# A change to a kernel

A Trainium2 kernel in raw Bass. Each change is traced through the code before it is run; then its result is given, and at the end why.

## The inputs

From the reference program:

~~~python
kernel_name = 'mk_seq_preln_d1_jaxref_r2_b5c8cb'
~~~

The reference program's inputs, by name, type and shape:

~~~text
L0_attn_x: float32 [4, 2048, 512]
L0_attn_conv_w: float32 [512, 1, 4]
L0_attn_conv_b: float32 [512]
L0_attn_Win: float32 [512, 80]
L0_attn_b_in: float32 [80]
L0_attn_Wout: float32 [16, 512]
L0_attn_b_out: float32 [512]
L0_attn_A_log: float32 [16]
L0_ffn_w_router: float32 [512, 64]
L0_ffn_b_router: float32 [64]
L0_ffn_we_gate: float32 [64, 512, 256]
L0_ffn_we_up: float32 [64, 512, 256]
L0_ffn_we_down: float32 [64, 256, 512]
L0_ffn_ws_gate: float32 [512, 256]
L0_ffn_ws_up: float32 [512, 256]
L0_ffn_ws_down: float32 [256, 512]
~~~

## The kernel

This version passes the check below. Parts that the changes do not touch are left out, as marked.

~~~python
from contextlib import ExitStack
import concourse.bass as bass
from concourse import mybir
ALU = mybir.AluOpType
ACT = mybir.ActivationFunctionType
AX = mybir.AxisListType
F32 = mybir.dt.float32
F32R = mybir.dt.float32r
BF16 = mybir.dt.bfloat16
I32 = mybir.dt.int32
U32 = mybir.dt.uint32
P = 128
B, L, D = 4, 2048, 512
T = B * L
DC = D // P
N_STATE, TAPS = 16, 4
PROJ = 3 * N_STATE
E, F, TOPK = 64, 256, 8
# ... lines 19 to 22 left out
LN_EPS = 1e-5
A_EPS = 1e-4
ROW = D + E
NB = T // P
TILES = T * TOPK // P + E
TABLE = (TILES // P + 1) * P
SUB = 4
# ... lines 30 to 35 stand in the diff
    if not isinstance(count, int) or count > 0:
        eng.wait_ge(sem, count)
def peeled(eng, n, body):
    body(0)
    with eng.Fori(1, n - 1) as i:
        body(i)
# ... lines 42 to 58 stand in the diff
        R = B * N_STATE
        block = ctx.enter_context(nc.Block())
        @block.gpsimd
        def _(pool):
            nc.gpsimd.memset(k.bias_raw[:], 0.0).then_inc(cleared, 1)
            nc.gpsimd.memset(k.ident[:], 0.0).then_inc(cleared, 1)
            nc.gpsimd.memset(k.tri[:], 1.0).then_inc(cleared, 1)
# ... lines 66 to 68 left out
            nc.gpsimd.iota(ahead_i[:], [[1, NB]], base=0, channel_multiplier=-1).then_inc(made, 1)
            nc.gpsimd.iota(left_i[:], [[0, P]], base=NB, channel_multiplier=-1).then_inc(made, 1)
            nc.gpsimd.iota(slot_i[:], [[1, P]], base=0, channel_multiplier=0).then_inc(made, 1)
            nc.gpsimd.iota(block_i[:], [[0, 1]], base=0, channel_multiplier=1).then_inc(made, 1)
            nc.gpsimd.iota(row_i[:], [[1, TABLE]], base=0, channel_multiplier=0).then_inc(made, 1)
            nc.gpsimd.iota(rank_i[:], [[P, TABLE]], base=0, channel_multiplier=1).then_inc(made, 1)
            nc.gpsimd.iota(k.tile_i[:], [[P, TILES // P + 1]], base=0, channel_multiplier=1).then_inc(made, 1)
            pool.wait_ge(cleared, 4)
            nc.gpsimd.affine_select(out=k.ident[:], in_=k.ident[:], compare_op=ALU.not_equal, fill=1.0,
                                    base=0, pattern=[[-1, P]], channel_multiplier=1).then_inc(made, 1)
            for tri in (k.tri, k.neg_tri):
                nc.gpsimd.affine_select(out=tri[:], in_=tri[:], compare_op=ALU.is_ge, fill=0.0,
                                        base=0, pattern=[[1, P]], channel_multiplier=-1).then_inc(made, 1)
        @block.vector
        def _(dve):
            nc.vector.memset(k.zeros[:], 0.0).then_inc(dve_made, 1)
# ... lines 85 to 92 stand in the diff
            nc.vector.tensor_copy(k.tile_f[:], k.tile_i[:])
            nc.vector.tensor_copy(block_f[:], block_i[:])
            dve.drain()
            nc.vector.tensor_scalar(k.last_weight[:, P - 1:P], k.rank_row[:, 0:1], 1.0, None, ALU.add)
            nc.vector.tensor_copy(k.ahead[:], ahead[:])
            nc.vector.tensor_scalar(k.is_ahead[:], ahead[:], 1.0, None, ALU.min)
            nc.vector.tensor_scalar(block_i[:], block_i[:], SUB - 1, None, ALU.bitwise_and)
            nc.vector.tensor_scalar(is_first[:], block_f[:], 0.0, float((SUB - 1) * L - P), ALU.is_equal, ALU.mult)
            dve.drain()
            nc.vector.tensor_copy(in_group[:], block_i[:])
            dve.drain()
            nc.vector.tensor_scalar(step[:], in_group[:], 0.0, float(P - SUB * L), ALU.is_equal, ALU.mult)
            dve.drain()
# ... lines 106 to 112 stand in the diff
            for b in range(B):
                for at in (0, R):
                    sp.dma_start(k.wout_raw[at + N_STATE * b:at + N_STATE * (b + 1), b, :], k.Wout).then_inc(k.wout_loaded, 16)
            sp.wait_ge(cleared, 1)
            for at in (R, R + 32):
                for b in range(B):
                    sp.dma_start(k.bias_raw[at:at + 1, b, :], k.b_out.unsqueeze(0)).then_inc(k.wout_loaded, 16)
            sp.dma_start(k.router_bias[:], k.b_router.partition_broadcast(P)).then_inc(k.wout_loaded, 16)
            sp.dma_start(k.rows[T:T + P, :], k.zeros[:]).then_inc(k.zeros_stored, 16)
            sp.dma_start(k.out[T:T + P, :], k.zeros[:, 0:D]).then_inc(k.zeros_stored, 16)
def ssm_inputs(nc, k):
    QT = 4
    QL = L // QT
    HB = 64
    with ExitStack() as ctx:
        def sb(name, shape, dt=F32):
            return ctx.enter_context(nc.sbuf_tensor(name, shape, dt))
        def ps(name, shape, dt=F32):
            return ctx.enter_context(nc.psum_tensor(name, shape, dt))
        def sem(name):
            return ctx.enter_context(nc.semaphore("a_" + name))
# ... lines 134 to 149 left out
        turned = [ps(f"a_turned{i}", [P, DC, P]) for i in range(4)]
        product = [ps(f"a_product{i}", [P, QL]) for i in range(2)]
        bias_ps = ps("a_bias_ps", [P, 1])
# ... lines 153 to 173 left out
        def _(sp):
# ... lines 175 to 178 left out
            for j in range(2):
                sp.dma_start(b_pair[0:N_STATE, j:j + 1], k.b_in[0:N_STATE].unsqueeze(1)).then_inc(w_loaded, 16)
# ... lines 181 to 237 left out
        def _(pe):
# ... lines 239 to 241 left out
            for c in range(DC):
                last = nc.tensor.matmul(bias_ps[0:PROJ, :], win48[:, c, :], conv_b[:, c:c + 1],
                                        start=(c == 0), stop=(c == DC - 1))
            last.then_inc(bias_summed, 1)
            def turn(b, q):
                for s in range(SUB):
# ... lines 248 to 250 left out
                    for c in range(DC):
                        last = nc.tensor.transpose(turned[s][:, c, :], xn[:, s, c * P:(c + 1) * P], k.ident[:])
                    last.then_inc(turned_done, 1)
            def project(b, q):
                pe.wait_ge(xnT_ready, NT * b + min(SUB * (q + 1) + 1, NT) + SUB)
                pe.wait_ge(proj_ready, QT * b + q + 1)
                for pair in range(2):
                    for c in range(DC):
                        at = QL * q + 2 * pair
                        last = nc.tensor.matmul(product[q % 2][:], wtap[:, pair, c, :], xnT[:, c, at:at + QL],
                                                start=(pair == 0 and c == 0), stop=(pair == 1 and c == DC - 1))
                last.then_inc(product_done, 1)
# ... lines 263 to 269 left out
        def _(act):
            for j, w in enumerate((k.ws_gate, k.ws_up)):
# ... lines 272 to 279 left out
            def keep_turned(b, q):
                act.wait_ge(product_done, QT * b + min(q + 2, QT))
                for s in range(SUB):
                    i = NT * b + SUB * q + s
                    act.wait_ge(turned_done, i + 1 + SUB)
                    at = 1 + P * (SUB * q + s)
                    nc.scalar.activation(xnT[:, :, at:at + P], turned[s][:], ACT.Identity).then_inc(xnT_ready, 1)
            def keep_product(b, q):
                act.wait_ge(product_done, QT * b + q + 1 + QT)
                if q == 0:
                    after(act, proj_stored, 96 * b)
                nc.scalar.activation(proj[:, QL * q:QL * (q + 1)], product[q % 2][:], ACT.Identity,
                                     bias=bias[:]).then_inc(proj_ready, 1)
            def batch(b):
# ... lines 294 to 301 left out
                for j in range(3):
                    for half in range(2):
                        at = HB * half + N_STATE * j
                        act.dma_start(k.proj[half, j, b], proj[at:at + N_STATE, half:L + half]).then_inc(proj_stored, 16)
            peeled(act, B, batch)
def scan_states(nc, k):
    R = B * N_STATE
    H = L // 2
    with ExitStack() as ctx:
        def sb(name, shape, dt=F32):
            return ctx.enter_context(nc.sbuf_tensor("s_" + name, shape, dt))
        def sem(name):
            return ctx.enter_context(nc.semaphore("s_" + name))
# ... lines 315 to 346 left out
        def _(sp):
            for at in range(0, P, N_STATE):
                sp.dma_start(a_log[at:at + N_STATE, :], k.A_log.unsqueeze(1)).then_inc(a_loaded, 16)
            def load(j, half, sem):
                rows = k.proj[half, j].rearrange("b n l -> (b n) l")
                for late in range(2):
                    sp.dma_start(part[R * late:R * late + R, j, half, :],
                                 rows[:, H * late:H * late + H]).then_inc(sem, 16)
# ... lines 355 to 402 left out
        def _(v):
# ... lines 404 to 461 left out
            for late in range(2):
                cols = slice(H * late, H * late + H)
# ... lines 464 to 466 left out
def token_tiles(nc, k):
    G = L // P
    with ExitStack() as ctx:
        def sb(name, shape, dt=F32):
            return ctx.enter_context(nc.sbuf_tensor("t_" + name, shape, dt))
        def ps(name, shape, dt=F32):
            return ctx.enter_context(nc.psum_tensor("t_" + name, shape, dt))
        def sem(name):
            return ctx.enter_context(nc.semaphore("t_" + name))
# ... lines 476 to 510 left out
        g_open = sb("g_open", [P, SUB, GROUPS])
        masked = sb("masked", [P, SUB, E])
        top = sb("top", [P, SUB, TOPK])
        struck = sb("struck", [P, SUB, E])
        chosen = sb("chosen", [P, 2, SUB, E], BF16)
        picked = sb("picked", [P, SUB, E])
        partial = sb("partial", [P, SUB, E // 2])
# ... lines 518 to 524 stand in the diff
        ps_h = ps("ps_h", [P, FC, P])
        ps_gu = [ps(f"ps_gu{i}", [P, 2, F]) for i in range(2)]
        ps_o = ps("ps_o", [P, D])
        ps_count = ps("ps_count", [E, SUB, P])
        first_y = (ps_y[:], ps_o[:], ps_gu[0][:].rearrange("p j f -> p (j f)"), ps_gu[1][:].rearrange("p j f -> p (j f)"))
        x_loaded = [sem(f"x_loaded{i}") for i in range(SUB)]
        chs_ready = sem("chs_ready")
# ... lines 532 to 559 left out
        ranks_loaded = sem("ranks_loaded")
        block = ctx.enter_context(nc.Block())
        rows = k.rows[0:T, :].rearrange("(b j p) d -> b j p d", j=G, p=P)
        out = k.out[0:T, :].rearrange("(b j p) d -> b j p d", j=G, p=P)
        def walk(eng, step):
            def pair(n, first, last):
                for half in range(2):
                    g = 2 * n + half
                    behind = half if first else 2
                    ahead = 1 - half if last else 2
                    for s in range(SUB):
                        step(g, half, s, behind, ahead)
# ... lines 572 to 577 left out
        def _(sp):
# ... lines 579 to 581 left out
            def store_xn(g, half, s):
                sp.wait_ge(normed, SUB * g + s + 1)
                sp.dma_start(rows[s, g, :, 0:D], xn[:, half, s, :]).then_inc(xn_stored[half], 16)
            def store_weights(g):
                sp.wait_ge(weights_ready, g + 1)
                for s in range(SUB):
                    sp.dma_start(rows[s, g, :, D:ROW], weights[:, s, :]).then_inc(weights_stored, 16)
            def store_counts(g, half):
                sp.wait_ge(counts_kept, g + 1)
# ... lines 591 to 597 stand in the diff
            def step(g, half, s, behind, ahead):
                if ahead >= 2:
                    load_x(g + 2, s)
                if ahead >= 1 and s >= 2:
                    for t in (2 * s - 4, 2 * s - 3):
                        store_xn(g + 1, 1 - half, t)
                if s >= 2:
# ... lines 605 to 616 left out
            walk(sp, step)
# ... lines 618 to 622 left out
            for half, g in enumerate((G - 2, G - 1)):
                store_counts(g, half)
            for half in range(2):
                sp.wait_ge(counts_stored[half], 16 * G // 2)
            load_ranks(SUB * (G - 2), NB)
            for g in (G - 2, G - 1):
                store_weights(g)
            for s in range(SUB):
                sp.wait_ge(out_stored[s], 16 * G)
# ... lines 632 to 638 stand in the diff
                pool.wait_ge(var_ready, g + 1)
                after(pool, normed, SUB * g)
                nc.gpsimd.tensor_tensor(rstd[:], var_eps[:], k.nhalf[:], ALU.pow).then_inc(rstd_ready, 1)
            def weigh(g, half):
                pool.wait_ge(chosen_ready, g + 1)
                after(pool, weights_ready, g)
                nc.gpsimd.tensor_tensor(picked[:], scores[:, half], chosen[:, half], ALU.mult)
# ... lines 646 to 658 left out
                after(pool, weights_stored, 16 * SUB * g)
                nc.gpsimd.tensor_tensor(weights[:], picked[:], total[:].unsqueeze(2).to_broadcast([P, SUB, E]),
                                        ALU.mult).then_inc(weights_ready, 1)
            def step(g, half, s, behind, ahead):
                if s == 1 and ahead >= 1:
# ... lines 664 to 669 left out
            walk(pool, step)
            weigh(G - 1, 1)
        @block.tensor
        def _(pe):
# ... lines 674 to 689 left out
            def turn_x(g, half, s):
# ... lines 691 to 694 left out
                for c in range(DC):
                    last = nc.tensor.transpose(ps_x[:, c, :], chunks[:, c, :], k.ident[:])
                last.then_inc(xt_done, 1)
            def gate_up(g, s, turned):
# ... lines 699 to 701 left out
                for j, (x, w) in enumerate(((xT_high, k.w_gu_high), (xT_high, k.w_gu_low), (xT_low, k.w_gu_high))):
# ... lines 703 to 706 left out
                    for c in range(DC):
                        last = nc.tensor.matmul(ps_gu[s % 2][:], x[:, s % 2, c, :], w[:, :, c, :],
                                                start=(j == 0 and c == 0), stop=(j == 2 and c == DC - 1))
                last.then_inc(gu_done, 1)
            def route(g, s):
# ... lines 712 to 714 left out
                for c in range(DC):
                    last = nc.tensor.matmul(ps_r[:, s, :], xT[:, s % 2, c, :],
                                            k.w_r[:, c, :], start=(c == 0), stop=(c == DC - 1))
                last.then_inc(r_done, 1)
            def down(g, s):
# ... lines 720 to 722 left out
                for j, (x, w) in enumerate(((hT_high, k.w_down_high), (hT_high, k.w_down_low), (hT_low, k.w_down_high))):
                    if x is hT_low:
                        pe.wait_ge(hT_low_ready, i + 2)
                    for c in range(FC):
                        last = nc.tensor.matmul(ps_o[:], x[:, s % 2, c, :], w[:, c, :],
                                                start=(j == 0 and c == 0), stop=(j == 2 and c == FC - 1))
                last.then_inc(o_done, 1)
            def turn_h(g, s):
# ... lines 731 to 734 left out
                for c in range(FC):
                    last = nc.tensor.transpose(ps_h[:, c, :], chunks[:, c, :], k.ident[:])
                last.then_inc(ht_done, 1)
            def count(g, half):
                pe.wait_ge(chosen_ready, g + 1)
                after(pe, counts_kept, g)
                for s in range(SUB):
# ... lines 742 to 747 left out
                    last = nc.tensor.matmul(ps_count[:, s, :], chosen[:, half, s, :], k.tri[:], start=True,
                                            stop=previous is None)
                    if previous is not None:
                        last = nc.tensor.matmul(ps_count[:, s, :], previous, k.neg_tri[:], start=False, stop=True)
                last.then_inc(counted, 1)
            def step(g, half, s, behind, ahead):
                if s < 2 and ahead >= 1:
# ... lines 755 to 757 left out
                elif ahead >= 1:
# ... lines 759 to 763 left out
                if s < 2 and ahead >= 1:
# ... lines 765 to 782 left out
            walk(pe, step)
# ... lines 784 to 787 left out
        def _(act):
# ... lines 789 to 792 left out
            def copy_states(g, half):
                after(act, y_done, SUB * (g - 1))
                nc.scalar.copy(chs[:, half], k.states[:, :, bass.ds(P * g, P)].bitcast(F32)).then_inc(chs_ready, 1)
            def normalize(g, half, s):
                if s == 0:
                    act.wait_ge(shift_ready, g + 1)
                    after(act, xn_stored[half], 8 * SUB * (g - half))
# ... lines 800 to 813 left out
            def score(g, half, s):
                i = SUB * g + s
                act.wait_ge(r_done, i + 1)
                if s == 0:
                    after(act, weights_ready, g - 1)
# ... lines 819 to 824 left out
            def keep_counts(g, half):
                act.wait_ge(counted, g + 1)
                after(act, counts_stored[half], 8 * (g - half))
                nc.scalar.copy(counts[:, half], ps_count[:]).then_inc(counts_kept, 1)
            def step(g, half, s, behind, ahead):
                if s == 1 and behind >= 2:
                    keep_counts(g - 2, half)
                if s == 1 and ahead >= 2:
                    copy_states(g + 2, half)
                if s >= 2 and ahead >= 1:
# ... lines 835 to 838 left out
                elif ahead >= 1:
# ... lines 840 to 847 left out
                elif ahead >= 1:
# ... lines 849 to 857 left out
            walk(act, step)
# ... lines 859 to 862 left out
        def _(v):
# ... lines 864 to 908 left out
            def finish(g, half, s):
                i = SUB * g + s
                v.wait_ge(o_done, i + 3)
                after(v, out_stored[s], 16 * g)
                nc.vector.tensor_tensor(y_out[:, s, :], x1[:, half, s, :], ps_o[:], ALU.add).then_inc(out_made, 1)
            def group_scores(g, half):
                v.wait_ge(scored, SUB * (g + 1) + SUB)
                nc.vector.tensor_tensor(biased[:], scores[:, half], k.router_bias[:].unsqueeze(1).to_broadcast(
# ... lines 917 to 936 left out
            def open_groups():
# ... lines 938 to 941 left out
                fourth = gsorted[:, :, TOP_GROUPS - 1:TOP_GROUPS].to_broadcast([P, SUB, GROUPS])
# ... lines 943 to 951 left out
                nc.vector.scalar_tensor_tensor(out=g_tied[:], in0=g_rank[:], scalar=float(TOP_GROUPS), in1=g_tied[:],
# ... lines 953 to 955 left out
            def choose(g, half):
                v.drain()
                nc.vector.tensor_tensor(
                    masked[:].rearrange("p s (g e) -> p (s g) e", e=GSIZE),
                    biased[:].rearrange("p s (g e) -> p (s g) e", e=GSIZE),
                    g_open[:].rearrange("p s g -> p (s g)").unsqueeze(2).to_broadcast([P, SUB * GROUPS, GSIZE]),
# ... lines 962 to 969 left out
                after(v, counted, g)
                after(v, weights_ready, g - 1)
                nc.vector.tensor_tensor(chosen[:, half], struck[:], masked[:], ALU.not_equal).then_inc(chosen_ready, 1)
            def step(g, half, s, behind, ahead):
                if s < 2 and ahead >= 1:
# ... lines 975 to 981 left out
                if s < 2 and ahead >= 1:
                    residual(g + 1, 1 - half, 2 * s + 1)
                    spread(g + 1, 1 - half, (2 * s, 2 * s + 1))
                if s == 1 and ahead >= 1:
                    variance()
                if s == 2 and ahead >= 1:
# ... lines 988 to 990 left out
                elif ahead >= 1:
# ... lines 992 to 1010 left out
            walk(v, step)
# ... lines 1012 to 1017 left out
def tile_table(nc, k):
    Q = TILES // P + 1
    with ExitStack() as ctx:
        def sb(name, shape, dt=F32):
            return ctx.enter_context(nc.sbuf_tensor("q_" + name, shape, dt))
        ones = sb("ones", [P, E])
        begun_i = sb("begun_i", [P, E], I32)
        tiles = sb("tiles", [P, E])
        used = sb("used", [P, E])
        upto = sb("upto", [P, E])
        last = sb("last", [P, 1])
        this = sb("this", [P, Q])
        before = sb("before", [P, Q])
# ... lines 1031 to 1033 left out
        first = sb("first", [P, Q])
        order_i = sb("order_i", [P, Q], I32)
        place_i = sb("place_i", [P, Q], I32)
# ... lines 1037 to 1041 left out
        order_of = sb("order_of", [P, E])
        two_before = sb("two_before", [P, Q])
        freed = sb("freed", [P, Q])
        reused = sb("reused", [P, Q])
        table = sb("table", [P, Q, 3], I32)
        ends = sb("ends", [E, 1])
        begins = sb("begins", [E, 1])
# ... lines 1049 to 1062 stand in the diff
        totalled = ctx.enter_context(nc.semaphore("q_totalled"))
        upto_made = ctx.enter_context(nc.semaphore("q_upto_made"))
        upto_turned = ctx.enter_context(nc.semaphore("q_upto_turned"))
        of_tile_made = ctx.enter_context(nc.semaphore("q_of_tile_made"))
        begins_made = ctx.enter_context(nc.semaphore("q_begins_made"))
        spread_out = ctx.enter_context(nc.semaphore("q_spread_out"))
        block = ctx.enter_context(nc.Block())
        @block.vector
        def _(v):
            nc.vector.memset(ones[:], 1.0)
            v.wait_ge(totalled, 1)
            nc.vector.tensor_scalar(begun_i[:], ps_total[:], float(P - 1), None, ALU.add)
# ... lines 1075 to 1083 left out
            nc.vector.tensor_scalar(last[:], upto[:, E - 1:E], -1.0, None, ALU.add)
            nc.vector.tensor_scalar(before[:], k.tile_f[:], -1.0, None, ALU.add)
            v.drain()
            nc.vector.tensor_scalar(this[:], k.tile_f[:], last[:], None, ALU.min)
            nc.vector.tensor_scalar(before[:], before[:], last[:], None, ALU.min)
            nc.vector.tensor_scalar(alive[:], k.tile_f[:], last[:], None, ALU.is_le)
            nc.vector.tensor_scalar(this_row[:], k.tile_row[0:E, :], last[0:E, :], None, ALU.min)
            v.wait_ge(upto_turned, 1)
            nc.vector.tensor_copy(ends[:], ps_turned[:, 0, 0:1])
            v.drain()
            nc.vector.tensor_tensor(begins[:], ends[:], ps_turned[:, 1, 0:1], ALU.subtract)
            v.drain()
            nc.vector.tensor_scalar(of_tile[:], this_row[:], begins[:], None, ALU.is_ge)
            nc.vector.tensor_scalar(begins[:], begins[:], float(P), None, ALU.mult)
            v.drain()
            nc.vector.scalar_tensor_tensor(out=of_tile[:], in0=this_row[:], scalar=ends[:], in1=of_tile[:],
# ... lines 1100 to 1106 stand in the diff
                for j, (tile, what, of) in enumerate(((this, expert, ones), (this, order, used),
                                                      (before, order_before, used), (this, first, tiles))):
                    nc.vector.scalar_tensor_tensor(out=scrap[:, 4 * q + j, :], in0=upto[:], scalar=tile[:, q:q + 1],
                                                   in1=of[:], op0=ALU.is_le, op1=ALU.mult, accum_out=what[:, q:q + 1])
            nc.vector.tensor_tensor(order_of[:], order_of[:], used[:], ALU.subtract)
            v.drain()
# ... lines 1113 to 1123 left out
            nc.vector.tensor_tensor(first[:], first[:], k.tile_f[:], ALU.subtract)
            nc.vector.tensor_scalar(place_i[:], order_i[:], WSLOTS - 1, None, ALU.bitwise_and)
            nc.vector.tensor_tensor(new[:], order_before[:], before[:], ALU.max)
            v.drain()
            nc.vector.tensor_tensor(first[:], first[:], alive[:], ALU.mult)
            nc.vector.tensor_copy(place[:], place_i[:])
            nc.vector.scalar_tensor_tensor(out=new[:], in0=expert[:], scalar=2.0, in1=new[:], op0=ALU.mult, op1=ALU.add)
            v.drain()
            nc.vector.scalar_tensor_tensor(out=table[:, :, 0], in0=new[:], scalar=float(WSLOTS), in1=place[:],
                                           op0=ALU.mult, op1=ALU.add)
            nc.vector.scalar_tensor_tensor(out=table[:, :, 1], in0=first[:], scalar=1.0, in1=k.tile_f[:],
                                           op0=ALU.add, op1=ALU.add)
            nc.vector.scalar_tensor_tensor(out=table[:, :, 2], in0=freed[:], scalar=1.0, in1=reused[:],
                                           op0=ALU.add, op1=ALU.add)
# ... lines 1138 to 1159 stand in the diff
        @block.sync
        def _(sp):
            sp.wait_ge(made, 1)
            sp.dma_start(k.table.rearrange("(q p) f -> p q f", p=P), table[:]).then_inc(stored, 16)
            sp.wait_ge(stored, 16)
            sp.dma_start(k.tiles[:], k.table.rearrange("t f -> (t f)").unsqueeze(0)).then_inc(stored, 16)
            sp.wait_ge(stored, 32)
def expert_tiles(nc, k):
# ... lines 1168 to 1171 left out
    with ExitStack() as ctx:
        def sb(name, shape, dt=F32):
            return ctx.enter_context(nc.sbuf_tensor("e_" + name, shape, dt))
        def ps(name, shape, dt=F32):
            return ctx.enter_context(nc.psum_tensor("e_" + name, shape, dt))
        def sem(name):
            return ctx.enter_context(nc.semaphore("e_" + name))
# ... lines 1179 to 1181 left out
        w_high = sb("w_high", [P, WSLOTS, W], F32R)
        w_low = sb("w_low", [P, WSLOTS, W], F32R)
        x_ids = sb("x_ids", [P, UNROLL], U32)
        y_ids = sb("y_ids", [P, UNROLL], U32)
        x = sb("x", [P, XS, ROW])
        weight = sb("weight", [P, SHORT])
        xT_high = sb("xT_high", [P, 2, DC, P], F32R)
        xT_low = sb("xT_low", [P, 2, DC, P], F32R)
        silu = sb("silu", [P, 2, F])
        h = sb("h", [P, 2, F])
# ... lines 1192 to 1198 stand in the diff
        tile_ids = sb("tile_ids", [P, TABLE])
        ps_x = ps("ps_x", [P, DC, P])
        ps_gu = [ps(f"ps_gu{i}", [P, 2, F]) for i in range(2)]
        ps_h = ps("ps_h", [P, FC, P])
        ps_find = [ps(f"ps_find{i}", [P, 2, P + 2]) for i in range(2)]
        ps_y = [ps(f"ps_y{i}", [P, D]) for i in range(2)]
        w_loaded = [sem(f"w_loaded{i}") for i in range(WS)]
# ... lines 1206 to 1217 left out
        PARTS = (slice(0, DOWN), slice(DOWN, W))
# ... lines 1219 to 1232 left out
        def walk(eng, step):
            for s in range(UNROLL):
                step(s, s)
            with eng.Fori(1, TILES // UNROLL - 1) as n:
                for s in range(UNROLL):
                    step(UNROLL * n + s, s)
            for s in range(UNROLL):
                step(TILES - UNROLL + s, s)
        def short_walk(eng, step):
            for i in range(UNROLL):
                step(i, i % SHORT, lambda ahead, i=i: (i + ahead) % UNROLL)
            with eng.Fori(UNROLL // SHORT, (TILES - UNROLL) // SHORT) as n:
                even = eng.snap((n & 1) * SHORT, min_val=0, max_val=SHORT)
                odd = eng.snap(SHORT - even, min_val=0, max_val=SHORT)
                for s in range(SHORT):
                    step(SHORT * n + s, s,
                         lambda ahead, s=s: ((even, odd)[(s + ahead) // SHORT % 2] + (s + ahead) % SHORT))
            for i in range(TILES - UNROLL, TILES):
                step(i, i % SHORT, lambda ahead, i=i: (i + ahead) % UNROLL)
        def exists(i):
            return not isinstance(i, int) or 0 <= i < TILES
        def entry(eng, i, field, most):
            return eng.value_load(k.tiles[0:1, bass.ds(3 * i + field, 1)], min_val=min(field, 1),
                                  max_val=most)
        class Words:
            def __init__(self, eng):
                self.eng, self.held = eng, [None] * UNROLL
            def load(self, i, s):
                if exists(i):
                    word = entry(self.eng, i, 0, 2 * WSLOTS * E - 1)
                    self.held[s % UNROLL] = [self.eng.snap(word & (WSLOTS - 1)), word]
            def place(self, s):
                return self.held[s][0]
            def is_new(self, s):
                return (self.held[s][1] & WSLOTS) > 0
            def expert(self, s):
                return self.held[s][1] // (2 * WSLOTS)
        def split_weights(eng, words, s, move):
            half = eng.snap(words.place(s) & 1)
# ... lines 1272 to 1274 left out
        def _(sp):
            words = Words(sp)
            def load_weights(i, s):
                words.load(i, s)
                e = sp.snap(words.expert(s), min_val=0, max_val=E - 1)
                half = sp.snap(words.place(s) & 1)
                after(sp, w_high_ready[0], i - WS + 1)
                sp.wait_ge(w_low_ready[1], entry(sp, i, 2, TILES + 2))
                sp.sem_inc(sp_begun, 1)
                for at, w in ((0, k.we_gate), (DC * F, k.we_up), (DOWN, k.we_down)):
                    sp.dma_start(w_raw[:, bass.ds(half, 1), at:at + DC * F],
                                 w[bass.ds(e, 1)].rearrange("o (p c) f -> p o (c f)", p=P),
# ... lines 1287 to 1290 left out
            def step(i, s):
# ... lines 1292 to 1298 left out
            walk(sp, step)
# ... lines 1300 to 1302 left out
        def _(pool):
            def gather(i, s):
                pool.wait_ge(ids_ready, i + 1)
                after(pool, xt_done, i - XS + 1)
                after(pool, weight_ready, i - XS + 1)
                pool.sem_inc(pool_begun, 1)
                pool.indirect_dma_start(x[:, s % XS, :], None, k.rows, bass.IndirectOffsetOnAxis(x_ids[:, s:s + 1], 0)) \
                    .then_inc(gathered[s % XS], 16)
            def add(i, s):
                first = entry(pool, i, 1, TILES)
                pool.wait_ge(y_made, i + 1)
                pool.wait_ge(retired, first)
                pool.sem_inc(pool_begun, 1)
                pool.indirect_dma_start(k.out, bass.IndirectOffsetOnAxis(y_ids[:, s:s + 1], 0), y[:, s % YS, :], None,
                                        compute_op=ALU.add).then_inc(added[s % YS], 16)
            def step(i, s):
# ... lines 1319 to 1324 left out
            walk(pool, step)
# ... lines 1326 to 1330 left out
        def _(pe):
            words = Words(pe)
            def turn_x(i, s):
                pe.wait_ge(gathered[s % XS], 16 // XS * (i - s % XS) + 16)
                after(pe, xT_low_ready, i)
                chunks = x[:, s % XS, 0:D].rearrange("p (q c) -> p c q", c=DC)
                for c in range(DC):
# ... lines 1338 to 1344 stand in the diff
                for t, e in enumerate(experts):
                    last = nc.tensor.matmul(ps_find[t // 2][:, t % 2, :], past[:, t, :],
                                            k.ranks[:, bass.ds(e, 1), :].rearrange("j o t -> j (o t)"), start=True,
                                            stop=True)
                    if t % 2 == 1:
                        last.then_inc(found, 2)
            def gate_up(i, s):
                place = words.place(s)
                high, low = (w[:, bass.ds(place, 1), 0:DOWN].rearrange("p o (j c f) -> p c (o j) f", j=2, c=DC)
# ... lines 1354 to 1356 left out
                after(pe, h_made, i - 1)
                n = 0
                for x, w in ((xT_high, high), (xT_high, low), (xT_low, high)):
                    if x is xT_low:
                        pe.wait_ge(xT_low_ready, i + 1)
                    for c in range(DC):
                        last = nc.tensor.matmul(ps_gu[s % 2][:], x[:, s % 2, c, :], w[:, c], start=(n == 0),
# ... lines 1364 to 1367 left out
                last.then_inc(gu_done, 1)
            def down(i, s):
                place = words.place(s)
                high, low = (w[:, bass.ds(place, 1), DOWN:W].rearrange("p o (c d) -> p c (o d)", c=FC)
# ... lines 1372 to 1374 left out
                after(pe, y_made, i - 1)
                n = 0
                for x, w in ((hT_high, high), (hT_high, low), (hT_low, high)):
                    if x is hT_low:
                        pe.wait_ge(hT_low_ready, i + 1)
                    for c in range(FC):
                        last = nc.tensor.matmul(ps_y[s % 2][:], x[:, s % 2, c, :], w[:, c], start=(n == 0),
                                                stop=(n == 3 * FC - 1))
                        n += 1
                last.then_inc(y_done, 1)
            def turn_h(i, s):
                pe.wait_ge(h_made, i + 1)
                after(pe, hT_low_ready, i)
                chunks = h[:, s % 2, :].rearrange("p (q c) -> p c q", c=FC)
                for c in range(FC):
                    last = nc.tensor.transpose(ps_h[:, c, :], chunks[:, c, :], k.ident[:])
                last.then_inc(ht_done, 1)
# ... lines 1392 to 1402 left out
            def step(i, s):
# ... lines 1404 to 1418 left out
            walk(pe, step)
# ... lines 1420 to 1423 left out
        def _(act):
            words = Words(act)
            def split_high(i, s, part):
                if part == 0:
                    act.wait_ge(w_loaded[s % WS], 48 // WS * (i - s % WS) + 48)
                    after(act, gu_done, i - WSLOTS + 1)
                else:
                    after(act, y_done, i - WSLOTS + 1)
                act.sem_inc(act_begun, 1)
                split_weights(act, words, s, lambda half, place: nc.scalar.copy(
                    w_high[:, bass.ds(place, 1), PARTS[part]], w_raw[:, bass.ds(half, 1), PARTS[part]]))
                act.drain().then_inc(w_high_ready[part], 1)
            def keep_x(i, s, slot):
                e = act.snap(words.expert(s), min_val=0, max_val=E - 1)
                act.wait_ge(xt_done, i + 1)
                after(act, gu_done, i - 1)
                nc.scalar.copy(xT_high[:, s % 2], ps_x[:]).then_inc(xT_high_ready, 1)
                after(act, retired, i - YS + 2)
                nc.scalar.copy(y_ids[:, bass.ds(slot, 1)], tile_ids[:, bass.ds(i, 1)])
                after(act, y_made, i - SHORT + 1)
                nc.scalar.copy(weight[:, s % SHORT:s % SHORT + 1],
                               x[:, bass.ds(slot, 1), bass.ds(e + D, 1)].rearrange("p o d -> p (o d)")) \
                    .then_inc(weight_ready, 1)
            def activate(i, s):
                act.wait_ge(gu_done, i + 1)
                after(act, h_made, i - 1)
                nc.scalar.activation(silu[:, s % 2, :], ps_gu[s % 2][:, 0, :], ACT.Silu).then_inc(silu_ready, 1)
            def keep_h(i, s):
                act.wait_ge(ht_done, i + 1)
                after(act, y_done, i - 1)
                nc.scalar.copy(hT_high[:, s % 2], ps_h[:]).then_inc(hT_high_ready, 1)
            def take_ids(i, column):
                act.wait_ge(picked, i + 1)
                nc.scalar.copy(x_ids[:, bass.ds(column, 1)], tile_ids[:, bass.ds(i, 1)]).then_inc(ids_ready, 1)
            def step(i, s, slot):
# ... lines 1459 to 1479 left out
            short_walk(act, step)
            keep_h(TILES - 1, SHORT - 1)
        @block.vector
        def _(v):
            words = Words(v)
            def split_low(i, s, part):
                v.wait_ge(w_high_ready[part], i + 1)
                v.sem_inc(dve_begun, 1)
                split_weights(v, words, s, lambda half, place: nc.vector.tensor_tensor(
                    w_low[:, bass.ds(place, 1), PARTS[part]], w_raw[:, bass.ds(half, 1), PARTS[part]],
                    w_high[:, bass.ds(place, 1), PARTS[part]].bitcast(F32), ALU.subtract))
                v.drain().then_inc(w_low_ready[part], 1)
            def keep_low(i, s):
                v.wait_ge(xT_high_ready, i + 1)
                after(v, gu_done, i - 1)
                nc.vector.tensor_tensor(xT_low[:, s % 2], ps_x[:], xT_high[:, s % 2].bitcast(F32),
                                        ALU.subtract).then_inc(xT_low_ready, 1)
            def keep_h_low(i, s):
                v.wait_ge(hT_high_ready, i + 1)
                after(v, y_done, i - 1)
                nc.vector.tensor_tensor(hT_low[:, s % 2], ps_h[:], hT_high[:, s % 2].bitcast(F32),
                                        ALU.subtract).then_inc(hT_low_ready, 1)
            def hidden(i, s):
                v.wait_ge(silu_ready, i + 1)
                after(v, ht_done, i - 1)
                nc.vector.tensor_tensor(h[:, s % 2, :], silu[:, s % 2, :], ps_gu[s % 2][:, 1, :],
                                        ALU.mult).then_inc(h_made, 1)
            def scale(i, s, slot):
                v.wait_ge(y_done, i + 1)
                v.wait_ge(weight_ready, i + 1)
                after(v, retired, i - YS + 2)
# ... lines 1511 to 1518 stand in the diff
                nc.vector.tensor_tensor(rest[:, t:t + 2], k.rank[:, bass.ds(i + t, 2)], ps_find[t // 2][:, :, P],
                                        ALU.subtract)
                v.drain()
                for u in range(2):
                    nc.vector.scalar_tensor_tensor(out=below[:, u], in0=ps_find[t // 2][:, u, 0:P],
                                                   scalar=rest[:, t + u:t + u + 1], in1=k.last_weight[:],
# ... lines 1525 to 1527 left out
                nc.vector.tensor_tensor(tile_ids[:, bass.ds(i + t, 2)], tokens[:, t:t + 2], ps_find[t // 2][:, :, P + 1],
                                        ALU.add).then_inc(picked, 2)
            def step(i, s, slot):
# ... lines 1531 to 1557 left out
            short_walk(v, step)
# ... lines 1559 to 1561 left out
def program(nc, x, conv_w, conv_b, Win, b_in, Wout, b_out, A_log, w_router, b_router,
            we_gate, we_up, we_down, ws_gate, ws_up, ws_down, out):
    with ExitStack() as ctx:
        def sb(name, shape, dt=F32):
            return ctx.enter_context(nc.sbuf_tensor(name, shape, dt))
# ... lines 1567 to 1576 left out
        k.b_router = b_router
        k.we_gate = we_gate
        k.we_up = we_up
        k.we_down = we_down
        k.ws_gate = ws_gate
        k.ws_up = ws_up
        k.ws_down = ws_down
# ... lines 1584 to 1596 stand in the diff
            def sb(name, shape, dt=F32):
# ... lines 1598 to 1606 stand in the diff
            k.tile_f = sb("tile_f", [P, TILES // P + 1])
            k.tile_row = sb("tile_row", [P, TABLE])
            k.rank_row = sb("rank_row", [P, TABLE])
            k.router_bias = sb("router_bias", [P, E])
            k.wout_high = sb("wout_high", [P, B, D], F32R)
            k.wout_low = sb("wout_low", [P, B, D], F32R)
            k.states = sb("states", [P, 2, L], F32R)
# ... lines 1614 to 1618 left out
            k.wout_loaded = early.enter_context(nc.semaphore("wout_loaded"))
            k.shared_loaded = early.enter_context(nc.semaphore("shared_loaded"))
            k.zeros_stored = early.enter_context(nc.semaphore("zeros_stored"))
            with ExitStack() as raw:
                k.zeros, k.wout_raw, k.bias_raw, k.w_gu, k.w_down = (
                    raw.enter_context(nc.sbuf_tensor(name, shape, F32)) for name, shape in
# ... lines 1625 to 1635 left out
def kernel(**inputs):
# ... lines 1637 to 1641 left out
    for name in _INS:
        a = np.ascontiguousarray(inputs[name])
        arrays["in_" + name] = a
        args.append(nc.dram_tensor("in_" + name, a.shape, mybir.dt.from_np(a.dtype), kind="ExternalInput").ap())
    args.append(nc.dram_tensor("out_0", (T + P, D), F32, kind="ExternalOutput").ap())
# ... lines 1647 to 1649 left out
~~~

## The check

Each version is built for the chip and then run in the instruction-level simulator with its race detector on. The run must end, and the outputs must be finite and agree with the reference within bounds. A version can fail by a data race, a semaphore race, a deadlock, NaN or inf, wrong values, a read of memory that it has not written, or a refusal by the build. The simulator fills memory that was never written with NaN and refuses most reads of bytes that still belong to an earlier tile. The race detector takes semaphore waits and drains, with what follows from them, as order. Queue order serves between TensorE's matmuls and transposes, except in the row-tile case below; on another engine it does not order a compute instruction's write after an earlier compute instruction's read, whatever the distance. It also counts as data races, when nothing orders them, two engines on one PSUM bank and 32-partition quadrant, reads included; two matmuls from different row tiles of one tiling mode into one bank and quadrant; and two Pool instructions in which different Q7 cores both read or both write the same 16 partitions, the cores being counted from each operand's start partition. A wait on an engine's compute instruction covers its earlier compute instructions. Most reads of SBUF or PSUM bytes last written under another tensor's name are refused, padding included.

## Change 1, to the kernel above

~~~diff
--- before.py
+++ after.py
@@ -30,6 +30,7 @@
 WSLOTS = 4
 UNROLL, SHORT = 8, 4
 NEG = -3.0e38
+FAR = float(1 << 20)
 class Shared:
     pass
 def after(eng, sem, count):
@@ -42,17 +43,17 @@
     body(n - 1)
 def constants(nc, k):
     with ExitStack() as ctx:
-        ahead_i = ctx.enter_context(nc.sbuf_tensor("ahead_i", [NB, NB], I32))
-        ahead = ctx.enter_context(nc.sbuf_tensor("ahead", [NB, NB], F32))
-        left_i = ctx.enter_context(nc.sbuf_tensor("left_i", [NB, P], I32))
+        ahead_i = ctx.enter_context(nc.sbuf_tensor("ahead_i", [P, NB], I32))
+        ahead = ctx.enter_context(nc.sbuf_tensor("ahead_f", [P, NB], F32))
+        left_i = ctx.enter_context(nc.sbuf_tensor("left_i", [P, P], I32))
         row_i = ctx.enter_context(nc.sbuf_tensor("row_i", [P, TABLE], I32))
         rank_i = ctx.enter_context(nc.sbuf_tensor("rank_i", [P, TABLE], I32))
-        slot_i = ctx.enter_context(nc.sbuf_tensor("slot_i", [NB, P], I32))
-        block_i = ctx.enter_context(nc.sbuf_tensor("block_i", [NB, 1], I32))
-        block_f = ctx.enter_context(nc.sbuf_tensor("block_f", [NB, 1], F32))
-        in_group = ctx.enter_context(nc.sbuf_tensor("in_group", [NB, 1], F32))
-        is_first = ctx.enter_context(nc.sbuf_tensor("is_first", [NB, 1], F32))
-        step = ctx.enter_context(nc.sbuf_tensor("step", [NB, 1], F32))
+        slot_i = ctx.enter_context(nc.sbuf_tensor("slot_i", [P, P], I32))
+        block_i = ctx.enter_context(nc.sbuf_tensor("block_i", [P, 1], I32))
+        block_f = ctx.enter_context(nc.sbuf_tensor("block_f", [P, 1], F32))
+        in_group = ctx.enter_context(nc.sbuf_tensor("in_group", [P, 1], F32))
+        is_first = ctx.enter_context(nc.sbuf_tensor("is_first", [P, 1], F32))
+        step = ctx.enter_context(nc.sbuf_tensor("step", [P, 1], F32))
         made = ctx.enter_context(nc.semaphore("consts_made"))
         cleared = ctx.enter_context(nc.semaphore("consts_cleared"))
         dve_made = ctx.enter_context(nc.semaphore("consts_dve_made"))
@@ -85,8 +86,15 @@
             nc.vector.memset(k.wout_raw[:], 0.0).then_inc(dve_made, 1)
             nc.vector.memset(k.last_weight[:], 1.0)
             dve.wait_ge(made, 7)
-            nc.vector.tensor_scalar(ahead[:], ahead_i[:], 0.0, None, ALU.max)
-            nc.vector.tensor_copy(k.left[:], left_i[:])
+            for rows, first in ((slice(0, NB), 0.0), (slice(NB, P), float(NB))):
+                nc.vector.tensor_scalar(ahead[rows], ahead_i[rows], first, 0.0, ALU.add, ALU.max)
+            nc.vector.tensor_scalar(block_i[:], block_i[:], NB - 1, None, ALU.bitwise_and)
+            for half in range(2):
+                for other in range(2):
+                    nc.vector.memset(k.not_half[E // 2 * half:E // 2 * half + E // 2, other, :], FAR * (half != other))
+            dve.drain()
+            for rows, first in ((slice(0, NB), 0.0), (slice(NB, P), float(NB))):
+                nc.vector.tensor_scalar(k.left[rows], left_i[rows], first, None, ALU.add)
             nc.vector.tensor_copy(k.slot_row[:], slot_i[:])
             nc.vector.tensor_copy(k.tile_row[:], row_i[:])
             nc.vector.tensor_copy(k.rank_row[:], rank_i[:])
@@ -106,7 +114,7 @@
             nc.vector.scalar_tensor_tensor(out=step[:], in0=step[:], scalar=float(L), in1=is_first[:], op0=ALU.add,
                                            op1=ALU.add)
             dve.drain()
-            nc.vector.tensor_copy(k.ranks[:, :, P + 1], step[:].to_broadcast([NB, E]))
+            nc.vector.tensor_copy(k.ranks[:, :, P + 1], step[:].to_broadcast([P, E // 2]))
         @block.sync
         def _(sp):
             sp.wait_ge(dve_made, 2)
@@ -518,7 +526,7 @@
         total = sb("total", [P, SUB])
         inverse = sb("inverse", [P, SUB])
         weights = sb("weights", [P, SUB, E])
-        counts = sb("counts", [E, 2, SUB, P], BF16)
+        counts = sb("counts", [E, 2, SUB, P])
         ps_y = ps("ps_y", [P, D])
         ps_x = ps("ps_x", [P, DC, P])
         ps_r = ps("ps_r", [P, SUB, E])
@@ -591,7 +599,9 @@
                 sp.dma_start(k.counts[bass.ds(SUB * g, SUB)].rearrange("s e t -> e s t"), counts[:, half]) \
                     .then_inc(counts_stored[half], 16)
             def load_ranks(at, to):
-                sp.dma_start(k.ranks[at:to, :, 0:P], k.counts[at:to]).then_inc(ranks_loaded, 16)
+                for half in range(2):
+                    sp.dma_start(k.ranks[NB * half + at:NB * half + to, :, 0:P].bitcast(F32),
+                                 k.counts[at:to, E // 2 * half:E // 2 * half + E // 2]).then_inc(ranks_loaded, 16)
             def store_out(g, s):
                 sp.wait_ge(out_made, SUB * g + s + 2)
                 sp.dma_start(out[s, g], y_out[:, s, :]).then_inc(out_stored[s], 16)
@@ -632,7 +642,7 @@
             for half in range(2):
                 sp.wait_ge(xn_stored[half], 16 * SUB * G // 2)
             sp.wait_ge(weights_stored, 16 * SUB * G)
-            sp.wait_ge(ranks_loaded, 32)
+            sp.wait_ge(ranks_loaded, 64)
         @block.gpsimd
         def _(pool):
             def deviation(g):
@@ -1049,14 +1059,14 @@
         begins_row = sb("begins_row", [E, P])
         this_row = sb("this_row", [E, TABLE])
         of_tile = sb("of_tile", [E, TABLE])
-        base = sb("base", [E, NB])
+        base = sb("base", [E, 2, NB])
         def ps(name, shape):
             return ctx.enter_context(nc.psum_tensor("q_" + name, shape, F32))
         ps_total = ps("ps_total", [P, E])
         ps_base = ps("ps_base", [E, NB])
-        ps_step = ps("ps_step", [NB, E])
+        ps_step = ps("ps_step", [P, E // 2])
         ps_turned = ps("ps_turned", [E, 2, P])
-        ps_begin = [ps(f"ps_begin{i}", [NB, 512]) for i in range(2)]
+        ps_begin = [ps(f"ps_begin{i}", [P, 512]) for i in range(2)]
         ps_first = [ps(f"ps_first{i}", [P, 512]) for i in range(2)]
         made = ctx.enter_context(nc.semaphore("q_made"))
         stored = ctx.enter_context(nc.semaphore("q_stored"))
@@ -1100,7 +1110,9 @@
                                            op0=ALU.is_lt, op1=ALU.mult).then_inc(of_tile_made, 1)
             nc.vector.tensor_copy(begins_row[:], begins[:].to_broadcast([E, P])).then_inc(begins_made, 1)
             v.wait_ge(totalled, 3)
-            nc.vector.tensor_scalar(base[:], ps_base[:], begins[:], None, ALU.add).then_inc(begins_made, 1)
+            nc.vector.scalar_tensor_tensor(out=base[:], in0=ps_base[:].unsqueeze(1).to_broadcast([E, 2, NB]),
+                                           scalar=begins[:], in1=k.not_half[:], op0=ALU.add,
+                                           op1=ALU.add).then_inc(begins_made, 1)
             nc.vector.tensor_copy(k.ranks[:, :, P], ps_step[:])
             v.drain()
             for q in range(Q):
@@ -1138,22 +1150,29 @@
             v.drain().then_inc(made, 1)
             for i, (at, to) in enumerate(((0, 512), (512, TABLE))):
                 v.wait_ge(spread_out, 2 * i + 2)
-                nc.vector.scalar_tensor_tensor(out=k.begin[:, at:to], in0=k.tile_row[0:NB, at:to], scalar=float(-P),
+                nc.vector.scalar_tensor_tensor(out=k.begin[:, at:to], in0=k.tile_row[:, at:to], scalar=float(-P),
                                                in1=ps_begin[i][:, 0:to - at], op0=ALU.mult, op1=ALU.add)
                 nc.vector.tensor_tensor(k.rank[:, at:to], k.rank_row[:, at:to], ps_first[i][:, 0:to - at], ALU.subtract)
         @block.tensor
         def _(pe):
-            totals = k.ranks[:, :, P - 1]
-            nc.tensor.matmul(ps_total[:], k.left[:], totals, start=True, stop=True).then_inc(totalled, 1)
-            nc.tensor.matmul(ps_base[:], totals, k.ahead[:], start=True, stop=True).then_inc(totalled, 1)
-            nc.tensor.matmul(ps_step[:], k.is_ahead[:], totals, start=True, stop=True).then_inc(totalled, 1)
+            totals = k.ranks[:, :, P - 1].bitcast(F32)
+            halves = [(slice(NB * half, NB * half + NB), slice(E // 2 * half, E // 2 * half + E // 2)) for half in range(2)]
+            for blocks, experts in halves:
+                last = nc.tensor.matmul(ps_total[:, experts], k.left[blocks], totals[blocks], start=True, stop=True)
+            last.then_inc(totalled, 1)
+            for blocks, experts in halves:
+                last = nc.tensor.matmul(ps_base[experts], totals[blocks], k.ahead[blocks], start=True, stop=True)
+            last.then_inc(totalled, 1)
+            for blocks, experts in halves:
+                last = nc.tensor.matmul(ps_step[blocks], k.is_ahead[blocks], totals[blocks], start=True, stop=True)
+            last.then_inc(totalled, 1)
             pe.wait_ge(upto_made, 1)
             nc.tensor.transpose(ps_turned[:, 0, :], upto[:], k.ident[:])
             nc.tensor.transpose(ps_turned[:, 1, :], tiles[:], k.ident[:]).then_inc(upto_turned, 1)
             pe.wait_ge(of_tile_made, 1)
             pe.wait_ge(begins_made, 2)
             for i, (at, to) in enumerate(((0, 512), (512, TABLE))):
-                nc.tensor.matmul(ps_begin[i][:, 0:to - at], base[:], of_tile[:, at:to], start=True,
+                nc.tensor.matmul(ps_begin[i][:, 0:to - at], base[:].rearrange("e h j -> e (h j)"), of_tile[:, at:to], start=True,
                                  stop=True).then_inc(spread_out, 1)
                 nc.tensor.matmul(ps_first[i][:, 0:to - at], begins_row[:], of_tile[:, at:to], start=True,
                                  stop=True).then_inc(spread_out, 1)
@@ -1192,7 +1211,7 @@
         hT_high = sb("hT_high", [P, 2, FC, P], F32R)
         hT_low = sb("hT_low", [P, 2, FC, P], F32R)
         y = sb("y", [P, YS, D])
-        past = sb("past", [NB, SHORT, P], BF16)
+        past = sb("past", [P, SHORT, P], F32R)
         rest = sb("rest", [P, SHORT])
         below = sb("below", [P, 2, P])
         tokens = sb("tokens", [P, SHORT])
@@ -1338,7 +1357,7 @@
                     last = nc.tensor.transpose(ps_x[:, c, :], chunks[:, c, :], k.ident[:])
                 last.then_inc(xt_done, 1)
             def expert_of(i):
-                return pe.snap(entry(pe, i, 0, 2 * WSLOTS * E - 1) // (2 * WSLOTS), min_val=0, max_val=E - 1)
+                return pe.snap(entry(pe, i, 0, 2 * WSLOTS * E - 1) // (2 * WSLOTS) & (E // 2 - 1), min_val=0, max_val=E // 2 - 1)
             def find(i, experts):
                 pe.wait_ge(marked, i + SHORT)
                 after(pe, picked, i)
@@ -1511,8 +1530,8 @@
                 nc.vector.tensor_scalar(y[:, bass.ds(slot, 1), :].rearrange("p o d -> p (o d)"), ps_y[s % 2][:],
                                         weight[:, s % SHORT:s % SHORT + 1], None, ALU.mult).then_inc(y_made, 1)
             def mark(i):
-                nc.vector.tensor_tensor(past[:], k.slot_row[:].unsqueeze(1).to_broadcast([NB, SHORT, P]),
-                                        k.begin[:, bass.ds(i, SHORT)].unsqueeze(2).to_broadcast([NB, SHORT, P]),
+                nc.vector.tensor_tensor(past[:], k.slot_row[:].unsqueeze(1).to_broadcast([P, SHORT, P]),
+                                        k.begin[:, bass.ds(i, SHORT)].unsqueeze(2).to_broadcast([P, SHORT, P]),
                                         ALU.is_ge).then_inc(marked, SHORT)
             def pick(i, t):
                 v.wait_ge(found, i + t + 2)
@@ -1584,13 +1603,13 @@
         k.out = out
         k.proj = nc.dram_tensor("ssm_proj", [2, PROJ // N_STATE, B, N_STATE, L], F32).ap()
         k.rows = nc.dram_tensor("token_rows", [T + P, ROW], F32).ap()
-        k.counts = nc.dram_tensor("rank_counts", [NB, E, P], BF16).ap()
+        k.counts = nc.dram_tensor("rank_counts", [NB, E, P], F32).ap()
         k.table = nc.dram_tensor("tile_table", [(TILES // P + 1) * P, 3], I32).ap()
         k.ident = sb("ident", [P, P])
-        k.slot_row = sb("slot_row", [NB, P])
+        k.slot_row = sb("slot_row", [P, P])
         k.last_weight = sb("last_weight", [P, P])
-        k.ranks = sb("ranks", [NB, E, P + 2], BF16)
-        k.begin = sb("begin", [NB, TABLE])
+        k.ranks = sb("ranks", [P, E // 2, P + 2], F32R)
+        k.begin = sb("begin", [P, TABLE])
         k.rank = sb("rank", [P, TABLE])
         k.tiles = sb("tiles", [1, TABLE * 3], I32)
         with ExitStack() as early:
@@ -1598,9 +1617,10 @@
                 return early.enter_context(nc.sbuf_tensor(name, shape, dt))
             k.tri = sb("tri", [P, P], BF16)
             k.neg_tri = sb("neg_tri", [P, P], BF16)
-            k.ahead = sb("ahead_bf", [NB, NB], BF16)
-            k.is_ahead = sb("is_ahead", [NB, NB], BF16)
-            k.left = sb("left", [NB, P], BF16)
+            k.ahead = sb("ahead", [P, NB])
+            k.is_ahead = sb("is_ahead", [P, NB])
+            k.left = sb("left", [P, P])
+            k.not_half = sb("not_half", [E, 2, NB])
             k.nhalf = sb("nhalf", [P, SUB])
             k.euler = sb("euler", [P, 1])
             k.tile_i = sb("tile_i", [P, TILES // P + 1], I32)
~~~

### Trace

1. Hunks in order, with NB = 8192/128 = 64, E = 64, TILES = 576, TABLE = 640.
- `FAR` = 2^20, a new constant.
- `constants` temporaries grow from 64 to 128 partitions; `ahead` is renamed `ahead_f`.
- VectorE builds `ahead` and `k.left` per partition half, masks `block_i` with 63, and memsets `k.not_half`.
- `k.ranks[:, :, P + 1]` is broadcast over [128, 32].
- `counts` becomes F32.
- `load_ranks` issues two DMAs; the final `ranks_loaded` wait goes from 32 to 64.
- `base` becomes [64, 2, 64]; `ps_step` [128, 32]; `ps_begin` [128, 512].
- `base` adds `not_half`; `k.begin` uses all 128 partitions.
- TensorE splits the `ps_total`, `ps_base` and `ps_step` matmuls into two halves each; `ps_begin` takes `base` as [64, 128].
- `past` becomes [128, 4, 128] F32R; `expert_of` masks with 31; `mark` covers 128 partitions.
- `k.counts` F32, `k.ranks` [128, 32, 130] F32R, `k.ahead`, `k.is_ahead`, `k.left` F32, `k.not_half` new.

2. Values in `constants`. `ahead_i[p, j] = j - p`. For p = 70 the added 64 gives j - 6, as for block 6. `left_i[p] = 64 - p`; for p = 70 it becomes 58 = 64 - 6. `block_i & 63` gives 6 for p = 70 and 0 for p = 64, so `is_first` fires on partitions 0 and 64. Both halves repeat the old table.

3. Order in `constants`. All iotas are covered by `dve.wait_ge(made, 7)`: the affine selects also increment `made`, but they follow the seven iotas on the same engine, and a wait on an instruction covers the earlier ones. The new in-place write of `block_i` is followed by the new `dve.drain()` before `tensor_copy(block_f[:], block_i[:])`. A further drain precedes the `SUB - 1` mask. `ahead` is read after both drains. The `not_half` memsets start at partitions 0 and 32 and cover [64, 2, 64] completely, on disjoint bytes. The drains order all of it.

4. `load_ranks`. Half 0 writes `k.ranks[at:to]` from experts 0..31, half 1 writes `k.ranks[64+at:64+to]` from experts 32..63. The printed call is `load_ranks(56, 64)`. The first call is among the lines left out; the old wait of 32 means two DMAs of 16, so two calls now give 4 × 16 = 64, which matches the new wait. Source and destination are both F32 after `.bitcast(F32)`, so the SP queue performs no cast. Whether the builder accepts bytes written as F32 as an F32R matmul operand in `find`, the Trainium skill does not say.

5. Space. `k.ranks` was 64 × 130 × 2 = 16,640 bytes per partition and is now 32 × 130 × 4 = 16,640. `counts` grows from 2,048 to 4,096, `past` from 1,024 to 2,048, `not_half` adds 512, `base` 256, `left` 256, `ahead` and `is_ahead` 128 each. Partition growth costs nothing extra per partition. The totals cannot be formed, since many allocations are left out. PSUM in `tile_table`: `ps_total`, `ps_base`, `ps_step`, `ps_turned`, two `ps_begin`, two `ps_first` are the same eight tensors, none above 2 KiB per partition.

6. The `ps_total` pair. `for blocks, experts in halves: nc.tensor.matmul(ps_total[:, experts], k.left[blocks], totals[blocks], start=True, stop=True)`.
- Trip 0: operands on partitions 0..63, K = 64, M = 128, N = 32; output partitions 0..127, columns 0..31 (bytes 0..127).
- Trip 1: operands on partitions 64..127, K = 64, M = 128; output partitions 0..127, columns 32..63 (bytes 128..255).

The Trainium skill, "TensorE: Matmul & The Clock Gate", states that the row position of a tile follows the start partition of `lhsT` and `rhs`, and that matmuls in distinct row groups run concurrently. Trip 0 is therefore the row tile at 0 and trip 1 the row tile at 64, both 64 × 128, one tiling mode.

7. Do the two share a bank and quadrant? `ps_total` is [128, 64] F32, 256 bytes per partition, one tensor, with the halves 128 bytes apart. The passing code wrote all of it with one matmul, which can target only one bank, so it lies inside one bank. Both trips write all four quadrants. The Trainium skill, "PSUM — Partial Sum Buffer", states that different row tiles may not access one bank at the same time, that software must synchronise them, and that disjoint columns do not help. Between the trips stands no wait and no drain; trip 0 carries no increment, and only `last.then_inc(totalled, 1)` follows trip 1. The check withdraws queue order across row tiles. The pair is a PSUM bank conflict, present on every schedule.

8. The zero region in the same pair. Trip 1's `start=True` clears the written-bits of the bank but leaves the data, and trip 0's group is closed, so columns 0..31 keep their sums. The values would be right; the fault of step 7 concerns order only.

9. The `ps_base` pair. Trip 0 writes partitions 0..31 (quadrant 0) from rows 0..63, trip 1 writes partitions 32..63 (quadrant 1) from rows 64..127, M = 32, N = 64. Different quadrants, so no conflict by the check's rule. The start partitions 0, 32 and 64 are among the allowed tile positions.

10. The `ps_step` pair. Trip 0 writes partitions 0..63, trip 1 partitions 64..127: quadrants 0, 1 against 2, 3, disjoint. `totalled` still reaches 1, 2, 3, matching `wait_ge(totalled, 1)` and `wait_ge(totalled, 3)`. `tensor_copy(k.ranks[:, :, P], ps_step[:])` has shape [128, 32] on both sides.

11. `base` and `begin`. `base[e, h, j] = ps_base[e, j] + begins[e] + FAR·(h ≠ half of e)`, one PSUM tensor input, SBUF operands starting at partition 0. As `lhsT` of [64, 128] it puts h·64 + j on the output partition. For a tile of expert 40, partitions 0..63 receive about 2^20, exact in F32, so `slot_row >= begin` is false there, and partitions 64..127 carry the old values. `expert_of` gives 40 & 31 = 8, since `//` binds before `&`; `k.ranks[64:128, 8]` holds expert 40. The contraction over 128 rows picks the right half, with N = 130 unchanged.

12. Weighing. Steps 2 to 4 and 8 to 11 close on printed lines. Two build risks stay open: the SBUF totals in step 5, with growth of a few KiB at most, and the F32R producer question in step 4; neither is shown to fail by a printed line. The conflict in step 7 is certain once `tile_table` runs, and no earlier phase shows a fault. The forecast is a data race between the two `ps_total` matmuls from row tiles 0 and 64 in one bank.

Verdict before the run: it fails with a data race (chance of passing: 6 in 100).

### Result

The version failed with a data race.

~~~text
PsumBankConflict: PSUM bank conflict (core 0): PE WRITE(q_ps_total) and the earlier PE WRITE(q_ps_total) both use PSUM bank 0, partitions 0-31, and nothing orders them: the earlier instruction is PE instruction #2436 and engine PE is only synchronized with PE instructions through #2435. PSUM collision: two Tensor Engine matmuls from different row tiles (stationary operands at SBUF partitions 0 and 64, tiling mode 64x128) write the same PSUM bank quadrant (partitions 0-127 and 0-127) without ordering. The PE array runs different row tiles of one tiling mode concurrently; on trn2 this is NRT error 1004 (PSUM_COLLISION) at 4 or more fp32 columns per matmul and silently wrong sums at 1-2 columns.
Prior Instruction I-5192 :  PE Matmult out=[dt.float32@q_ps_total_set:[[64, 128], [1, 32]]] in=[dt.float32@ranks_set+127:[[4160, 64], [130, 32]], dt.float32@left_set:[[128, 64], [1, 128]]] start_tensor_calc=True stop_tensor_calc=True tile_size=(64, 128) tile_position=(0, 0) 
Current Instruction I-5193 :  PE Matmult out=[dt.float32@q_ps_total_set+32:[[64, 128], [1, 32]]] in=[dt.float32@ranks_set+266367:[[4160, 64], [130, 32]], dt.float32@left_set+8192:[[128, 64], [1, 128]]] start_tensor_calc=True stop_tensor_calc=True tile_size=(64, 128) tile_position=(64, 0)  update:S[q_totalled]++1
~~~

## Trying a fix

Step 7 found this fault: I-5192 and I-5193, from row tiles 0 and 64, both write `q_ps_total` in bank 0 unordered; PE is synchronized only through #2435. The second matmul must wait for the first's completion; both consumer thresholds on `totalled` then rise by one.

~~~diff
--- before.py
+++ after.py
@@ -1081,5 +1081,5 @@
         def _(v):
             nc.vector.memset(ones[:], 1.0)
-            v.wait_ge(totalled, 1)
+            v.wait_ge(totalled, 2)
             nc.vector.tensor_scalar(begun_i[:], ps_total[:], float(P - 1), None, ALU.add)
             v.drain()
@@ -1110,5 +1110,5 @@
                                            op0=ALU.is_lt, op1=ALU.mult).then_inc(of_tile_made, 1)
             nc.vector.tensor_copy(begins_row[:], begins[:].to_broadcast([E, P])).then_inc(begins_made, 1)
-            v.wait_ge(totalled, 3)
+            v.wait_ge(totalled, 4)
             nc.vector.scalar_tensor_tensor(out=base[:], in0=ps_base[:].unsqueeze(1).to_broadcast([E, 2, NB]),
                                            scalar=begins[:], in1=k.not_half[:], op0=ALU.add,
@@ -1158,7 +1158,8 @@
             totals = k.ranks[:, :, P - 1].bitcast(F32)
             halves = [(slice(NB * half, NB * half + NB), slice(E // 2 * half, E // 2 * half + E // 2)) for half in range(2)]
-            for blocks, experts in halves:
-                last = nc.tensor.matmul(ps_total[:, experts], k.left[blocks], totals[blocks], start=True, stop=True)
-            last.then_inc(totalled, 1)
+            for half, (blocks, experts) in enumerate(halves):
+                after(pe, totalled, half)
+                nc.tensor.matmul(ps_total[:, experts], k.left[blocks], totals[blocks], start=True,
+                                 stop=True).then_inc(totalled, 1)
             for blocks, experts in halves:
                 last = nc.tensor.matmul(ps_base[experts], totals[blocks], k.ahead[blocks], start=True, stop=True)
~~~

The first `ps_total` matmul now raises `totalled`, and TensorE waits for 1 before the second, so the bank is never shared by unordered row tiles. VectorE reads `ps_total` at 2 and the other products at 4. The `ps_base` and `ps_step` pairs keep separate quadrants. A left-out wait on `totalled` would be a risk, though its readers are likely all printed. Later faults in the F32R lookup could have been hidden, but the values appear exact. Chance of passing: 83 in 100.

The patched version passed the check.

The pass confirms the wait in `after(pe, totalled, half)` and the new thresholds 2 and 4 together; no hunk ran alone, and the patched version was not run on a chip. It cures the fault with no order beyond the need and gives up only the overlap of the two `ps_total` matmuls. The cause's "must wait" is one cure: a separate bank for one half would also avoid the conflict.

## Why change 1 failed

The rule comes from the check and from the page on PSUM that step 7 names: different row tiles of one tiling mode may not write one bank and quadrant at the same time, and software must order them. Before the change one matmul wrote all of `ps_total`, so there was no pair to order. A chip would be harmed too: each matmul writes 32 fp32 columns, and the page reports error 1004 from 4 columns up (not run on a chip).

The trace in hindsight. The forecast before the run was right, and steps 6 and 7 decided it. Step 4 inferred the first `load_ranks` call from the old wait of 32, that call being left out; step 5 could not form the SBUF totals. The build accepted the kernel, which settles both open doubts of step 12 for the builder: space and the F32R operand. The patched version keeps the `ps_base` and `ps_step` pairs unchanged and passes, so steps 9 and 10 hold for the check on the order of those pairs; their count of `totalled` is now 4 rather than 3. Step 8 goes too far in "concerns order only": its account of the written-bits holds, but on a chip the collision itself ends the run with an error, so right values cannot be counted on there. The values of step 11 agree with the pass. The trace named no second fault, and none showed.

To carry over. When one matmul is split into several whose operands start at different partitions, list the PSUM bank and quadrants each writes. Any two from different row tiles of one tiling mode that share both need a semaphore wait or a drain between them, even on disjoint columns.
